# A change to a kernel

A Trainium2 kernel in raw Bass. Each change is traced through the code before it is run; then its result is given, and at the end why.

## The inputs

From the reference program:

~~~python
kernel_name = 'mk_cond_seq_d2_seqx_r4_4ecc62'
~~~

The reference program's inputs, by name, type and shape:

~~~text
x: float32 [16, 256, 256]
cond_1024: float32 [16, 256]
mask_BxS_bf1: bool [16, 256]
L0_cond_w_proj: float32 [512, 256]
L0_cond_b_proj: float32 [512]
L0_cond_rms_weight: float32 [256]
L1_cond_wq: float32 [256, 256]
L1_cond_bq: float32 [256]
L1_cond_wk: float32 [256, 256]
L1_cond_bk: float32 [256]
L1_cond_wv: float32 [256, 256]
L1_cond_bv: float32 [256]
L1_cond_wo: float32 [256, 256]
L1_cond_bo: float32 [256]
L1_cond_ln1_g: float32 [256]
L1_cond_ln1_b: float32 [256]
L1_cond_ada1_w: float32 [256, 512]
L1_cond_ada1_b: float32 [512]
L1_cond_ln2_g: float32 [256]
L1_cond_ln2_b: float32 [256]
L1_cond_ada2_w: float32 [256, 512]
L1_cond_ada2_b: float32 [512]
L1_cond_ff_w1: float32 [256, 1024]
L1_cond_ff_b1: float32 [1024]
L1_cond_ff_w2: float32 [1024, 256]
L1_cond_ff_b2: float32 [256]
~~~

## The kernel

This version passes the check below. Parts that the changes do not touch are left out, as marked.

~~~python
from contextlib import ExitStack
import numpy as np
import concourse.bass as bass
from concourse import mybir
F32 = mybir.dt.float32
F32R = mybir.dt.float32r
U8 = mybir.dt.uint8
ACT = mybir.ActivationFunctionType
ALU = mybir.AluOpType
AX = mybir.AxisListType
P = 128
NB, SEQ, D = 16, 256, 256
NH, HD = 16, 16
FF = 1024
NT = SEQ // P
KD = D // P
MF = FF // P
PAIRS = NH // 2
QUADS = NH // 4
STK = 64
VW = 32
EPS_RMS, EPS_LN, EPS_Q = 1e-6, 1e-5, 1e-5
ROUND = 1.5 * 2.0 ** 23
MASKED = 1e30
V_G, V_B, V_ADA, V_BV, V_F1, V_SPLIT, V_SEL = 0, 4, 8, 16, 18, 26, 27
V_ONE = V_SEL + NB
V_N = V_ONE + 1
R_QK, R_O, R_F, R_N = 0, 2 * D, 3 * D, 4 * D
SETUP_COND = 10
SETUP_WSUM = SETUP_COND + 1
SETUP_WQ = SETUP_WSUM + 2 * KD + 7
SETUP_EMB = SETUP_WQ + 4
SETUP_AFF = SETUP_EMB + 4
SETUP_ALL = SETUP_AFF + 5
PE_CT, PE_SUM, PE_EMB, PE_ADA, PE_BIAS = 1, 2, 3, 4, 5
def build(nc, x_in, cond, cond_t, mask, wproj_t, rows48, vecs, bias_row, rope, ident_in,
          wqkv_in, wo_in, ada1_in, ada2_in, w1_in, w2_in, out):
    with ExitStack() as ctx:
        def sb(name, shape, dt=F32):
            return ctx.enter_context(nc.sbuf_tensor(name, shape, dt))
        def pb(name, shape):
            return ctx.enter_context(nc.psum_tensor(name, shape, F32))
        def sem(name):
            return ctx.enter_context(nc.semaphore(name))
        X = sb("X", [P, NB * NT, D])
# ... lines 46 to 135 left out
        v_done, v_ready, vmask_ready = sem("v_done"), sem("v_ready"), sem("vmask_ready")
        bt_done, rec_ready, on_ready, ont_done, on_f, on_hi, ont_ready = (
            sem(n) for n in ("bt_done", "rec_ready", "on_ready", "ont_done", "on_f", "on_hi", "ont_ready"))
        wo_done, x2_ready = sem("wo_done"), sem("x2_ready")
        bn2_s, mv2_ready, rstd2_s, rstd2_ready, xh2_ready = (sem(n) for n in ("bn2_s", "mv2_ready", "rstd2_s", "rstd2_ready", "xh2_ready"))
        xt2_done, h2_f, h2_hi, h2T_ready, f1_done = (sem(n) for n in ("xt2_done", "h2_f", "h2_hi", "h2T_ready", "f1_done"))
        gelued, g_hi, g_ready, f2_done, y_ready = (sem(n) for n in ("gelued", "g_hi", "g_ready", "f2_done", "y_ready"))
        stored = [sem("stored0"), sem("stored1")]
        def ff_bank(m):
            return (s1, s2)[m // 4][:, m // 2 % 2, m % 2, :]
        def wait(eng, s, value):
            if not isinstance(value, int) or value > 0:
                eng.wait_ge(s, value)
        def pipeline(eng, iteration):
            for b in range(-3, 2):
                iteration(b, b % 2, b // 2)
            with eng.Fori(0, (NB - 5) // 2) as i:
                for u in range(2):
                    iteration(i * 2 + (2 + u), u, i + 1)
            for b in range(2 + (NB - 5) // 2 * 2, NB):
                iteration(b, b % 2, b // 2)
        def live(b):
            return not isinstance(b, int) or 0 <= b < NB
        def first(b):
            return isinstance(b, int) and b == -3
        def last(b):
            return isinstance(b, int) and b == NB - 1
        def feed_forward(eng, iteration):
            for n in range(1, 4):
                iteration(n, n % 2, n // 2)
            with eng.Fori(0, (NB - 5) // 2) as i:
                for u in range(2):
                    iteration(i * 2 + (4 + u), u, i + 2)
            for n in range(4 + (NB - 5) // 2 * 2, NB + 1):
                iteration(n, n % 2, n // 2)
        block = ctx.enter_context(nc.Block())
        def by(s, per, n):
            return lambda batch: (s, batch * per + n)
        USES = [(0, 1, by(stk_ready[1], 4, 1)), (1, 1, by(stk_ready[1], 4, 2)),
# ... lines 175 to 178 left out
                (1, 1, by(mrow_ready, 2, 1)),
                (2, 1, by(v_ready, 1, 1)), (0, -1, by(on_f, 1, 1)),
                (1, 2, by(stk_ready[0], 4, 1)), (2, 2, by(stk_ready[0], 4, 2)),
                (0, 2, by(stk_ready[0], 4, 3)), (1, 2, by(stk_ready[0], 4, 4)),
# ... lines 183 to 186 left out
        def bank(k):
            return mb[USES[k][0]]
        def bank_free(eng, b, k):
            m = USES[k][0]
            while True:
                b, k = (b, k - 1) if k else (b - 1, len(USES) - 1)
                if isinstance(b, int) and b < -3:
                    return
                if USES[k][0] == m and live(b + USES[k][1]):
                    break
            s, value = USES[k][2](b + USES[k][1])
            wait(eng, s, value)
# ... lines 199 to 213 left out
            def load_x(b, par):
                sp.dma_start(X[:, bass.ds(b * NT, NT), :],
                             x_in[bass.ds(b * SEQ, SEQ), :].rearrange("(t p) n -> p t n", p=P)).then_inc(x_loaded[par], 16)
# ... lines 217 to 225 left out
            def maxima_to_stacks(par, u):
                for j in range(2):
                    sp.dma_start(qst[STK * j:STK * j + 1, par, 4 * u:4 * u + 4, :].bitcast(F32),
                                 mrow[32 * u + 4 * j:32 * u + 4 * j + 4, :].bitcast(F32)).then_inc(max_in[u], 16)
            def iteration(b, par, hb):
                if live(b):
                    wait(sp, mrow_ready, 2 * b + 2)
                    maxima_to_stacks(par, 1)
                if live(b) and live(b + 4):
                    wait(sp, x_loaded[par], (hb + 2) * 16)
                    load_x(b + 4, par)
                if live(b + 1):
                    wait(sp, mrow_ready, 2 * b + 3)
                    maxima_to_stacks(1 - par, 0)
            pipeline(sp, iteration)
            def store(n, par, hn):
                if live(n - 1):
                    wait(sp, y_ready, n)
                    sp.dma_start(out[bass.ds((n - 1) * SEQ, SEQ), :].rearrange("(t p) n -> p t n", p=P),
                                 yout[:, 1 - par]).then_inc(stored[1 - par], 16)
# ... lines 246 to 264 left out
            def on_lower(n):
                if live(n):
                    wait(pool, on_hi, n + 1)
                    g.tensor_tensor(onT[:, 1], onf[:], onT[:, 0].bitcast(F32), ALU.subtract).then_inc(ont_ready, 1)
            def iteration(b, par, hb):
                f, s, l = b + 2, b + 1, b + 3
                def inverse_rms():
                    if live(l):
                        wait(pool, squared, l + 1)
                        g.tensor_tensor(ss2[:], ss[:], eps_rms[:], ALU.add).then_inc(rin_s, 1)
                        wait(pool, rin_s, l + 1)
                        wait(pool, scaled, l)
                        g.tensor_tensor(rin[:], ss2[:], neg_half[:, 0:NT], ALU.pow).then_inc(rin_ready, 1)
# ... lines 278 to 285 left out
                def add_bo():
                    if live(f):
                        if isinstance(f, int) and f == 0:
                            pool.wait_ge(bias_ready, 1)
                        wait(pool, xh_ready, f + 1)
                        x1 = X[:, bass.ds(f * NT, NT), :]
                        g.tensor_tensor(x1, x1, bias_sb[:, 0:1, :].to_broadcast([P, NT, D]), ALU.add).then_inc(bo_added, 1)
# ... lines 293 to 297 left out
                def add(t):
                    if live(f):
                        wait(pool, rotated, 2 * f + t + 1)
                        wait(pool, hi_ready, 2 * (f - 1) + t + 1)
                        g.tensor_tensor(qk[:, t, :], rot[:, t, 0, :], rot[:, t, 1, :], ALU.add).then_inc(summed, 1)
# ... lines 303 to 314 left out
                def lower(t):
                    if live(f):
                        wait(pool, hi_ready, 2 * f + t + 1)
                        slots = tok[:, t].rearrange("p a h (s e) -> p a h s e", e=HD)
                        src = qk[:, t, :].rearrange("p (a h e) -> p a h e", a=2, e=HD)
                        g.tensor_tensor(slots[:, 0, :, 3, :], src[:, 0], slots[:, 0, :, 1, :].bitcast(F32), ALU.subtract)
                        g.tensor_tensor(slots[:, 1, :, 2, :], src[:, 1], slots[:, 1, :, 1, :].bitcast(F32), ALU.subtract)
                        g.tensor_copy(slots[:, 1, :, 0, 1:2],
                                      mask_b[:, bass.ds(f, 1), t:t + 1].to_broadcast([P, NH, 1])).then_inc(tok_ready, 1)
# ... lines 324 to 342 left out
            def rstd2(n):
                if live(n):
                    wait(pool, mv2_ready, n + 1)
                    g.tensor_tensor(var2[:], mv[:, :, 1], eps_ln[:], ALU.add).then_inc(rstd2_s, 1)
                    wait(pool, rstd2_s, n + 1)
                    wait(pool, xh2_ready, n)
                    g.tensor_tensor(rstd[:], var2[:], neg_half[:], ALU.pow).then_inc(rstd2_ready, 1)
            def h2_lower(n, par):
                if live(n):
                    wait(pool, h2_hi, n + 1)
                    g.tensor_tensor(hT[:, par, 1], hf[:], hT[:, par, 0].bitcast(F32), ALU.subtract).then_inc(h2T_ready, 1)
            def g_lower(n, par, i):
                if live(n):
                    wait(pool, g_hi, 4 * n + i + 1)
                    m = slice(2 * i, 2 * i + 2)
                    g.tensor_tensor(g_l[:, par, m, :], g_f[i], g_h[:, par, m, :].bitcast(F32), ALU.subtract).then_inc(g_ready, 1)
            def add_b2(n):
                if live(n):
                    wait(pool, xh2_ready, n + 1)
                    x2 = X[:, bass.ds(n * NT, NT), :]
                    g.tensor_tensor(x2, x2, bias_sb[:, 1:2, :].to_broadcast([P, NT, D]), ALU.add).then_inc(b2_added, 1)
            def ff_iteration(n, par, hn):
                rstd2(n + 1)
                g_lower(n, par, 0)
                g_lower(n, par, 1)
                h2_lower(n + 1, 1 - par)
                g_lower(n, par, 2)
                g_lower(n, par, 3)
                add_b2(n)
# ... lines 372 to 381 left out
        def _(act):
            def exp(b, p):
                if live(b):
                    wait(act, s2_done, 8 * b + p + 1)
                    if p % 2 == 0:
                        wait(act, pv_done, 4 * b + p // 2 - 1)
                    nc.scalar.activation(prob[:, (p // 2) % 2, 2 * (p % 2):2 * (p % 2) + 2].rearrange("p j t n -> p (j t n)"),
                                         s2[:].rearrange("p j t n -> p (j t n)"), ACT.Exp,
                                         scale=1.0 / float(np.sqrt(HD))).then_inc(exped, 1)
            def mix_out(b, par, g):
                if live(b):
                    wait(act, pv_done, 4 * b + g + 1)
                    if g == 0:
                        wait(act, bt_done, 2 * (b - 1))
                    nc.scalar.copy(oT[:, par, g, :], po[:, 0:SEQ]).then_inc(ot_ready, 1)
            def stack(n, par, u, w):
                if live(n):
                    t, keys = w // 2, w % 2
                    src = bank((U_STK0, U_STK1)[u][w])[:].rearrange("p (i n) -> p i n", i=4)
                    wait(act, tq_done[u], 4 * n + w + 1)
                    wait(act, s2_done, 8 * (n - 2) + 4 * (u + 1))
                    nc.scalar.copy((qst, kst)[keys][:, par, 4 * u:4 * u + 4, t * P:(t + 1) * P], src).then_inc(stk_ready[u], 1)
            def hi(f, t):
                if live(f):
                    wait(act, summed, 2 * f + t + 1)
                    wait(act, tq_done[1], 4 * (f - 1) + 2 * t + 2)
                    slots = tok[:, t].rearrange("p a h (s e) -> p a h s e", e=HD)
                    src = qk[:, t, :].rearrange("p (a h o e) -> p a h o e", a=2, o=1, e=HD)
                    nc.scalar.copy(slots[:, 0, :, 1:3, :], src[:, 0].to_broadcast([P, NH, 2, HD]))
                    nc.scalar.copy(slots[:, 1, :, 1:4:2, :],
                                   src[:, 1].to_broadcast([P, NH, 2, HD])).then_inc(hi_ready, 1)
            def mix_affine(n):
                if live(n):
                    wait(act, ont_done, n + 1)
                    wait(act, ont_ready, n)
                    for k in range(KD):
                        a = nc.scalar.activation(onf[:, k, :], bank(U_ONT)[:, k * SEQ:(k + 1) * SEQ], ACT.Identity,
                                                 bias=vec[:, V_BV + k:V_BV + k + 1])
                    a.then_inc(on_f, 1)
            def affine2(n, src):
                if live(n):
                    wait(act, xt2_done, n + 1)
                    wait(act, h2T_ready, n)
                    for k in range(KD):
                        a = nc.scalar.activation(hf[:, k, :], src[:, k * SEQ:(k + 1) * SEQ], ACT.Identity,
                                                 bias=aff[:, 1, KD + k, bass.ds(n, 1)], scale=aff[:, 0, KD + k, bass.ds(n, 1)])
                    a.then_inc(h2_f, 1)
            def gelu(n, i):
                if live(n):
                    wait(act, f1_done, 4 * n + i + 1)
                    wait(act, g_ready, 4 * (n - 1) + i + 1)
                    for u in range(2):
                        m = 2 * i + u
                        a = nc.scalar.activation(g_f[i][:, u, :], ff_bank(m), ACT.Gelu, bias=vec[:, V_F1 + m:V_F1 + m + 1])
                    a.then_inc(gelued, 1)
            def ff_iteration(n, par, hn):
                gelu(n, 0)
                gelu(n, 1)
                affine2(n + 1, mb[1])
                gelu(n, 2)
                gelu(n, 3)
# ... lines 443 to 509 left out
        def _(dve):
            v = nc.vector
            count = [0]
            def step(ins):
                count[0] += 1
                ins.then_inc(dve_setup, 1)
                dve.wait_ge(dve_setup, count[0])
# ... lines 517 to 555 left out
            def column(c, n):
                return vec[:, c:c + n].rearrange("p (m o) -> p m o", o=1).to_broadcast([P, n, NB])
# ... lines 558 to 563 left out
            def setup_rest():
                step(v.tensor_copy(brow_h, brow))
                step(v.scalar_tensor_tensor(out=brow_r[:], in0=brow_h.bitcast(F32), scalar=vec[:, V_SPLIT:V_SPLIT + 1], in1=brow,
                                            op0=ALU.mult, op1=ALU.add))
                dve.wait_ge(zeroed, 11)
                step(v.tensor_copy(ones_r[:], vec[:, V_ONE:V_ONE + 1].to_broadcast([P, P])))
                step(v.tensor_copy(mask_f[:], mask_u8[:]))
                step(v.tensor_scalar(mask_b[:], mask_f[:], -1.0, MASKED, ALU.add, ALU.mult))
                assert count[0] == SETUP_ALL
                dve.wait_ge(pool_setup, 3)
            def maxima(s, p):
                if live(s):
                    u, i = p // 4, p % 4
                    wait(dve, s1_done, 8 * s + p + 1)
                    if i == 0:
                        wait(dve, mt_done, 2 * (s - 1) + u + 1)
                    dst = nmax[:, u].rearrange("p t (j i) -> p j t i", i=4)
                    v.tensor_reduce(dst[:, 8 * u:8 * u + 2, :, i:i + 1], s1[:], AX.X, ALU.max, negate=True).then_inc(maxed, 1)
            def maxima_row(n, u):
                if live(n):
                    wait(dve, mt_done, 2 * n + u + 1)
                    wait(dve, max_in[u], 32 * n)
                    v.tensor_copy(mrow[32 * u:32 * u + 8, :], bank((U_MT0, U_MT1)[u])[32 * u:32 * u + 8, 0:SEQ]).then_inc(mrow_ready, 1)
            def rotate(f, t):
                if live(f):
                    src = bank(U_QK[t])[:].rearrange("p (h e) -> p h e", e=HD)
                    swap = bank(U_QK[t])[:].rearrange("p (h i two) -> p h i two", i=HD // 2, two=2)[:, :, :, ::-1]
                    wait(dve, qk_done, 2 * f + t + 1)
                    wait(dve, summed, 2 * (f - 1) + t + 1)
                    v.tensor_tensor(rot[:, t, 0, :].rearrange("p (h e) -> p h e", e=HD), src,
                                    rope_sb[:, 0, t:t + 1, :].to_broadcast([P, 2 * NH, HD]), ALU.mult)
                    v.tensor_tensor(rot[:, t, 1, :].rearrange("p (h i two) -> p h i two", i=HD // 2, two=2), swap,
                                    rope_sb[:, 1, t:t + 1, :].rearrange("p o (i two) -> p o i two", two=2)
                                    .to_broadcast([P, 2 * NH, HD // 2, 2]), ALU.mult).then_inc(rotated, 1)
            def normalise(n, t):
                if live(n):
                    src = bank(U_BT[t])[:].rearrange("p (h e) -> p h e", e=VW)
                    wait(dve, bt_done, 2 * n + t + 1)
                    v.reciprocal(rec[:, t, :], src[:, :, HD]).then_inc(rec_ready, 1)
                    wait(dve, rec_ready, 2 * n + t + 1)
                    wait(dve, ont_done, n)
                    v.tensor_tensor(on[:, t, :].rearrange("p (h e) -> p h e", e=HD), src[:, :, 0:HD],
                                    rec[:, t, :].rearrange("p (h o) -> p h o", o=1).to_broadcast([P, NH, HD]),
                                    ALU.mult).then_inc(on_ready, 1)
            def on_upper(n):
                if live(n):
                    wait(dve, on_f, n + 1)
                    wait(dve, wo_done, n)
                    v.tensor_copy(onT[:, 0], onf[:]).then_inc(on_hi, 1)
            def residual(n):
                if live(n):
                    wait(dve, wo_done, n + 1)
                    wait(dve, bo_added, n + 1)
                    x2 = X[:, bass.ds(n * NT, NT), :]
                    v.tensor_tensor(x2, bank(U_WO)[:].rearrange("p (t n) -> p t n", t=NT), x2, ALU.add).then_inc(x2_ready, 1)
# ... lines 619 to 690 left out
            def h2_upper(n, par):
                if live(n):
                    wait(dve, h2_f, n + 1)
                    wait(dve, f1_done, 4 * (n - 1))
                    v.tensor_copy(hT[:, par, 0], hf[:]).then_inc(h2_hi, 1)
# ... lines 696 to 711 left out
            def g_upper(n, par, i):
                if live(n):
                    if i == 0:
                        wait(dve, f2_done, n - 1)
                    wait(dve, gelued, 4 * n + i + 1)
                    v.tensor_copy(g_h[:, par, 2 * i:2 * i + 2, :], g_f[i]).then_inc(g_hi, 1)
# ... lines 718 to 745 left out
        def _(pe):
            def mm(o, lhs, rhs, start=True, stop=True):
                return nc.tensor.matmul(o, lhs, rhs, start=start, stop=stop, skip_group_check=True)
            def mm3(o, lhs, rhs, start=True, stop=True):
                mm(o, lhs[0], rhs[0], start, False)
                mm(o, lhs[0], rhs[1], False, False)
                return mm(o, lhs[1], rhs[0], False, stop)
# ... lines 753 to 765 left out
                        a = mm(mb[2][0:48, :], cqT[:, k, :], wpq[:, k, :], k == 0, k == KD - 1)
                    a.then_inc(pe_setup, 1)
                for m in range(4):
                    c = (m // KD * 2 + n) * KD + m % KD
                    for k in range(KD):
                        a = mm(po[:, c * NB:(c + 1) * NB], ada_sb[n][:, k, m * P:(m + 1) * P],
                               condT[:, k, :], k == 0, k == KD - 1)
            a.then_inc(pe_setup, 1)
            pe.wait_ge(dve_setup, SETUP_EMB)
            def scores(b, par, p):
                if live(b):
                    if p % 4 == 0:
                        wait(pe, max_in[p // 4], 32 * (b + 1))
                    wait(pe, exped, 8 * b + p)
                    for t in range(NT):
                        for j in range(2):
                            r = slice(STK * j, STK * (j + 1))
                            a = mm(s2[:, j, t, :], kst[r, par, p, t * P:(t + 1) * P], qst[r, par, p, :])
                    a.then_inc(s2_done, 1)
            def scores_for_max(s, par, p):
                if live(s):
                    if isinstance(s, int) and s == 0 and p == 0:
                        pe.wait_ge(bias_ready, 1)
                    if p % 4 == 0:
                        wait(pe, stk_ready[p // 4], 4 * (s + 1))
                    wait(pe, maxed, 8 * s + p)
                    for t in range(NT):
                        for j in range(2):
                            r = slice(STK * j, STK * (j + 1))
                            a = mm(s1[:, j, t, :], qst[r, par, p, t * P:(t + 1) * P], kst[r, par, p, :])
                    a.then_inc(s1_done, 1)
            def mix(b, par, g):
                if live(b):
                    wait(pe, exped, 8 * b + 2 * g + 2)
                    if g == 0:
                        wait(pe, v_ready, b + 1)
                        wait(pe, vmask_ready, b + 1)
                    wait(pe, ot_ready, 4 * b + g)
                    for t in range(NT):
                        for j in range(4):
                            a = mm(po[VW * j:VW * (j + 1), 0:SEQ], val[:, par, t, 4 * g + j, :], prob[:, g % 2, j, t, :],
                                   t == 0, t == NT - 1)
                    a.then_inc(pv_done, 1)
            def stack(b, n, u, w):
                if live(n):
                    t, keys, k = w // 2, w % 2, (U_STK0, U_STK1)[u][w]
                    if u == 0 and keys == 0:
                        wait(pe, tok_ready, 2 * n + t + 1)
                    bank_free(pe, b, k)
                    src = tok[:, t, keys].rearrange("p (i j) s -> p i (j s)", j=2).bitcast(F32)
                    for i in range(4):
                        a = nc.tensor.transpose(bank(k)[:, i * P:(i + 1) * P], src[:, 4 * u + i, :], ident[:])
                    a.then_inc(tq_done[u], 1)
            def maxima_t(b, n, u):
                if live(n):
                    k = (U_MT0, U_MT1)[u]
                    wait(pe, maxed, 8 * n + 4 * (u + 1))
                    bank_free(pe, b, k)
                    for t in range(NT):
                        a = nc.tensor.transpose(bank(k)[:, t * P:(t + 1) * P], nmax[:, u, t, :], ident[:])
                    a.then_inc(mt_done, 1)
            def project_qk(b, f, par, t):
                if live(f):
                    if isinstance(f, int) and f == 0 and t == 0:
                        pe.wait_ge(dve_setup, SETUP_ALL)
                        mm(s1[:, 0].rearrange("p t n -> p (t n)"), ones_r[:], brow_r[:, R_O:R_N]).then_inc(pe_setup, 1)
                        pe.wait_ge(pool_setup, 2)
                    if t == 0:
                        wait(pe, hT_ready, f + 1)
                    bank_free(pe, b, U_QK[t])
                    for k in range(KD):
                        mm3(bank(U_QK[t])[:], [hT[:, par, a, k, t * P:(t + 1) * P] for a in (0, 1)],
                            [wqkv[:, a, k, 0:2 * D] for a in (0, 1)], k == 0, False)
                    mm(bank(U_QK[t])[:], ones_r[:], brow_r[:, R_QK:R_QK + 2 * D], False, True).then_inc(qk_done, 1)
            def project_v(b, s, par):
                if live(s):
                    bank_free(pe, b, U_V)
                    for t in range(NT):
                        for k in range(KD):
                            a = mm3(bank(U_V)[:, t * D:(t + 1) * D], [hT[:, par, a, k, t * P:(t + 1) * P] for a in (0, 1)],
                                    [wqkv[:, a, k, 2 * D:3 * D] for a in (0, 1)], k == 0, k == KD - 1)
                    a.then_inc(v_done, 1)
            def mix_back(b, n, par, t):
                if live(n):
                    wait(pe, ot_ready, 4 * n + 4)
                    bank_free(pe, b, U_BT[t])
                    for g in range(QUADS):
                        a = nc.tensor.transpose(bank(U_BT[t])[:, g * P:(g + 1) * P], oT[:, par, g, t * P:(t + 1) * P], ident[:])
                    a.then_inc(bt_done, 1)
            def mix_t(b, n):
                if live(n):
                    wait(pe, on_ready, 2 * n + 2)
                    bank_free(pe, b, U_ONT)
                    for k in range(KD):
                        for t in range(NT):
                            a = nc.tensor.transpose(bank(U_ONT)[:, k * SEQ + t * P:k * SEQ + (t + 1) * P],
                                                    on[:, t, k * P:(k + 1) * P], ident[:])
                    a.then_inc(ont_done, 1)
            def project_out(b, n):
                if live(n):
                    wait(pe, ont_ready, n + 1)
                    bank_free(pe, b, U_WO)
                    for t in range(NT):
                        o = bank(U_WO)[:, t * D:(t + 1) * D]
                        for k in range(KD):
                            a = mm3(o, [onT[:, a, k, t * P:(t + 1) * P] for a in (0, 1)], [wo[:, a, k, :] for a in (0, 1)],
                                    k == 0, k == KD - 1)
                    a.then_inc(wo_done, 1)
            def rows_ab(b, l):
                if live(l):
                    wait(pe, sel_ready, l + 1)
                    bank_free(pe, b, U_AB)
                    mm(bank(U_AB)[:], sel_b[:], emb_r[:]).then_inc(ab_done, 1)
            def x_t(b, l):
                if live(l):
                    wait(pe, xh_ready, l + 1)
                    bank_free(pe, b, U_XT)
                    for k in range(KD):
                        for t in range(NT):
                            a = nc.tensor.transpose(bank(U_XT)[:, k * SEQ + t * P:k * SEQ + (t + 1) * P],
                                                    xh[:, t, k * P:(k + 1) * P], ident[:])
                    a.then_inc(xt_done, 1)
            def iteration(b, par, hb):
                f, s, l, odd = b + 2, b + 1, b + 3, 1 - par
                def attend(p):
                    scores(b, par, p)
                    scores_for_max(s, odd, p)
                    if p == 0:
                        mix(b - 1, odd, 3)
                    elif p % 2 == 0:
                        mix(b, par, p // 2 - 1)
                    if last(b) and p >= 5 and p < 7:
                        pe.wait_ge(pool_setup, 4)
                        ff1(0, 0, p - 5)
                attend(0)
                stack(b, s, 1, 0)
                stack(b, s, 1, 1)
                attend(1)
                stack(b, s, 1, 2)
                stack(b, s, 1, 3)
                maxima_t(b, b, 1)
                if last(b):
                    x2_t(0, x2_bank0)
                attend(2)
                rows_ab(b, l)
                project_qk(b, f, par, 0)
                mix_back(b, b - 1, odd, 0)
                attend(3)
                project_qk(b, f, par, 1)
                mix_back(b, b - 1, odd, 1)
                attend(4)
                maxima_t(b, s, 0)
                project_v(b, s, odd)
                attend(5)
                mix_t(b, b - 1)
                stack(b, f, 0, 0)
                stack(b, f, 0, 1)
                attend(6)
                stack(b, f, 0, 2)
                stack(b, f, 0, 3)
                attend(7)
                project_out(b, b - 1)
                x_t(b, l)
                if last(b):
                    x2_t(1, mb[1])
            def x2_t(n, dst):
                if live(n):
                    wait(pe, xh2_ready, n + 1)
                    wait(pe, h2_f, n)
                    for k in range(KD):
                        for t in range(NT):
                            a = nc.tensor.transpose(dst[:, k * SEQ + t * P:k * SEQ + (t + 1) * P],
                                                    xh[:, t, k * P:(k + 1) * P], ident[:])
                    a.then_inc(xt2_done, 1)
            def ff1(n, par, i):
                if live(n):
                    if i == 0:
                        wait(pe, h2T_ready, n + 1)
                    wait(pe, gelued, 4 * (n - 1) + i + 1)
                    for m in (2 * i, 2 * i + 1):
                        for k in range(KD):
                            a = mm3(ff_bank(m), [w1[:, a, k, m * P:(m + 1) * P] for a in (0, 1)],
                                    [hT[:, par, a, k, :] for a in (0, 1)], k == 0, k == KD - 1)
                    a.then_inc(f1_done, 1)
            def ff2(n, par, t, half):
                if live(n):
                    if t == 0:
                        wait(pe, g_ready, 4 * n + 2 * half + 2)
                        if half == 0:
                            wait(pe, y_ready, n - 1)
                    o = mb[2 * par][:, t * D:(t + 1) * D]
                    for m in range(4 * half, 4 * half + 4):
                        a = mm3(o, [g[:, par, m, t * P:(t + 1) * P] for g in (g_h, g_l)], [w2[:, a, m, :] for a in (0, 1)],
                                m == 0, m == MF - 1)
                    if half and t:
                        a.then_inc(f2_done, 1)
            def ff_iteration(n, par, hn):
                for i in range(4):
                    ff1(n, par, i)
                    if isinstance(n, int) and n == 1:
                        if i == 0:
                            project_out(NB, NB - 1)
                        elif i == 2:
                            pe.wait_ge(x2_ready, NB)
                    ff2(n - 1, 1 - par, i // 2, i % 2)
                    if i == 1:
                        x2_t(n + 1, mb[1])
            pipeline(pe, iteration)
            mix(NB - 1, 1, 3)
            ff1(0, 0, 2)
            pe.wait_ge(h2_f, 2)
            mix_back(NB, NB - 1, 1, 0)
            mix_back(NB, NB - 1, 1, 1)
            ff1(0, 0, 3)
            mix_t(NB, NB - 1)
            feed_forward(pe, ff_iteration)
def kernel(**inputs):
    import concourse.bacc as _bacc
    from concourse.bass_utils import run_bass_kernel_spmd as _run
    a = {k: np.ascontiguousarray(v) for k, v in inputs.items()}
    def columns(v):
        return v.reshape(-1, P).T
    inv_freq = (np.float32(1.0) / np.float32(10000.0) ** (np.arange(HD // 2, dtype=np.float32) / np.float32(HD // 2))).astype(np.float32)
    freqs = np.arange(SEQ, dtype=np.float32)[:, None] * inv_freq[None, :]
    cos = np.repeat(np.cos(freqs), 2, axis=1)
    sin = np.repeat(np.sin(freqs), 2, axis=1)
    sin[:, ::2] = -sin[:, ::2]
    rope = np.stack([cos, sin]).astype(np.float32).reshape(2, NT, P, HD).transpose(2, 0, 1, 3)
    split = np.zeros((P, 1), np.float32)
    split[32:] = -1.0
    ones = np.zeros((P, 1), np.float32)
    ones[[0, 32]] = 1.0
    select = np.zeros((P, NB), np.float32)
    select[0:NB] = select[32:32 + NB] = np.eye(NB, dtype=np.float32)
    vecs = np.concatenate([columns(a[k]) for k in (
        "L1_cond_ln1_g", "L1_cond_ln2_g", "L1_cond_ln1_b", "L1_cond_ln2_b")] + [
        columns(a[k])[:, c * KD:(c + 1) * KD] for c in range(2) for k in ("L1_cond_ada1_b", "L1_cond_ada2_b")] + [
        columns(a[k]) for k in ("L1_cond_bv", "L1_cond_ff_b1")] + [split, select, ones], axis=1)
    rows = np.concatenate([a["L0_cond_b_proj"], a["L0_cond_rms_weight"]])
    ins = {
        "x": a["x"].reshape(NB * SEQ, D),
        "cond": a["cond_1024"],
        "cond_t": a["cond_1024"].T,
        "mask": a["mask_BxS_bf1"].view(np.uint8).reshape(NB, NT, P).transpose(2, 0, 1),
        "wproj_t": a["L0_cond_w_proj"].T,
        "rows48": np.broadcast_to(rows, (48, rows.size)),
        "vecs": vecs,
        "bias_row": np.concatenate([a["L1_cond_bq"], a["L1_cond_bk"], a["L1_cond_bo"], a["L1_cond_ff_b2"]])[None, :],
        "rope": rope,
        "ident": np.eye(P, dtype=np.float32),
        "wqkv": np.concatenate([a["L1_cond_wq"], a["L1_cond_wk"], a["L1_cond_wv"]], axis=1),
        "wo": a["L1_cond_wo"],
        "ada1": a["L1_cond_ada1_w"],
        "ada2": a["L1_cond_ada2_w"],
        "w1": a["L1_cond_ff_w1"],
        "w2": a["L1_cond_ff_w2"],
    }
    nc = _bacc.Bacc("TRN2", target_bir_lowering=False, num_devices=1)
    arrays, args = {}, []
    for name, v in ins.items():
        arrays[f"in_{name}"] = v = np.ascontiguousarray(v)
        args.append(nc.dram_tensor(f"in_{name}", v.shape, mybir.dt.from_np(v.dtype), kind="ExternalInput").ap())
    args.append(nc.dram_tensor("out_0", (NB * SEQ, D), F32, kind="ExternalOutput").ap())
    build(nc, *args)
    r = _run(nc, [arrays], core_ids=[0])
    return r.results[0]["out_0"].reshape(NB, SEQ, D)
~~~

## The check

Each version is built for the chip and then run in the instruction-level simulator with its race detector on. The run must end, and the outputs must be finite and agree with the reference within bounds. A version can fail by a data race, a semaphore race, a deadlock, NaN or inf, wrong values, a read of memory that it has not written, or a refusal by the build. The simulator fills memory that was never written with NaN and refuses most reads of bytes that still belong to an earlier tile.

## Change 1, to the kernel above

~~~diff
--- before.py
+++ after.py
@@ -964,6 +964,8 @@
                     ff1(n, par, i)
                     if isinstance(n, int) and n == 1:
                         if i == 0:
+                            pe.wait_ge(on_f, NB)
+                        elif i == 1:
                             project_out(NB, NB - 1)
                         elif i == 2:
                             pe.wait_ge(x2_ready, NB)
~~~

### Trace

1. The single hunk is in the PE `ff_iteration`, in the `n == 1` special case. At `i == 0`, `project_out(NB, NB - 1)` gives way to `pe.wait_ge(on_f, NB)`. At `i == 1`, `project_out(NB, NB - 1)` now runs. The `i == 2` arm, `pe.wait_ge(x2_ready, NB)`, stays. Touched are semaphores `on_f`, `ont_ready` and `wo_done`, the bank of `U_WO`, and the order against `ff2(0, 0, ...)`, which writes `mb[0]`.

2. PE order before, for n=1, par=1: ff1(1,1,0), project_out(16,15), ff2(0,0,0,0), ff1(1,1,1), ff2(0,0,0,1), x2_t(2,mb[1]), ff1(1,1,2), wait x2_ready>=16, ff2(0,0,1,0), ff1(1,1,3), ff2(0,0,1,1). After: ff1(1,1,0), wait on_f>=16, ff2(0,0,0,0), ff1(1,1,1), project_out(16,15), ff2(0,0,0,1), x2_t(2,mb[1]), and the rest unchanged. For n=2, the Fori trips and n=16 nothing changes, since the test needs n equal to the int 1.

3. Does ff2(0,0,0,0) overwrite `mb[0]` while it is still being read? Its `o = mb[2 * par][:, t * D:(t + 1) * D]` gives `mb[0]`, columns 0:256. The preceding user is `mix_t(NB, NB - 1)`, whose entry `(0, -1, by(on_f, 1, 1))` names bank 0. ACT reads it in `mix_affine(15)`, with both k activations ahead of `a.then_inc(on_f, 1)`. Previously `wait(pe, ont_ready, n + 1)` with value 16 covered this through on_lower, on_hi and on_f. The new wait on_f>=16 means mix_affine(15) has completed, because ACT is a strict FIFO and the increment is on its last engine instruction. The bank is therefore released before the first write.

4. Can on_f reach 16 at that point? mix_affine(15) needs ont_done 16, given by `mix_t(NB, NB - 1)`, which PE issued before `feed_forward`. It also needs ont_ready 15, from n=14. Neither depends on project_out(15). The increments are one per batch, 0 through 15, so 16 is reached exactly and no further increment follows to confuse the wait.

5. Does project_out now damage the open accumulation in `mb[0]`? After ff2(0,0,0,0) the group has consumed m=0..3, and m=4..7 follow with start false. A start matmul in the same bank would clear its has_written bits, as the Trainium skill's PSUM page says. The `U_WO` entry of `USES` is left out. The passing program runs x2_t(2) into `mb[1]` after project_out and before its x2_ready wait, and likewise ff2(0) into `mb[0]`. With U_WO in bank 0, residual(15) would have been unordered against ff2(0). That leaves bank 1 or 2, likely bank 2, which also fits x2_ready being waited for before ff2(1) writes `mb[2]`. The group in `mb[0]` is untouched, and ff1 writes only `s1`/`s2`.

6. Does project_out have its operands at the later spot? It keeps `wait(pe, ont_ready, n + 1)` and `bank_free`. `onT` is not rewritten, as `on_upper` has no batch 16. `X` is updated only by residual(15) after wo_done 16. The later place moves this in time but not in order, and x2_ready>=16 is still waited for after project_out has been issued.

7. Is there a cycle? PE must now clear ff2(0,0,0,0)'s g_ready>=2 and ff1(1,1,1)'s gelued>=2 before giving wo_done 16. gelued 2 needs f1_done 2, from ff1(0,0,0) and ff1(0,0,1) in the last pipeline iteration. g_ready 2 needs g_hi 2, from `g_upper(0,0,0)` and `g_upper(0,0,1)`, whose printed waits are f2_done -1 (skipped) and gelued. None names wo_done.

8. The remaining cycle would come from DVE program order: residual(15), waiting for wo_done 16, standing ahead of g_upper(0,0,1). The DVE tail is left out (lines 718 to 745), as are the ACT and Pool tails, so this stays open. PE issues ff1(0,0,0) and ff1(0,0,1) long before mix_t(15), so their GELU and split can stand well before residual(15). Nothing printed places them behind it.

9. What of ff2's g and `w2` inputs? g_h and g_l are covered by g_ready>=2. The w2 preparation is left out; the printed `pe.wait_ge(pool_setup, 4)` comes earlier, and its link to w2 is not shown. The second half still waits for g_ready 4, after project_out as before. wait_ge on an existing name is legal, and no space grows.

10. The riskiest new access is ff2(0,0,0,0)'s write of `mb[0]` before project_out, closed by `pe.wait_ge(on_f, NB)`. The residual doubt is a deadlock through the unseen DVE order. The forecast is a pass.

Verdict before the run: it passes the check (chance of passing: 78 in 100).

### Result

The version passed the check.

## Why change 1 passed

A near version failed with a data race:

~~~text
PsumBankConflict: PSUM bank conflict (core 0): PE WRITE(mb0) and the earlier Activation READ(mb0) both use PSUM bank 5, partitions 0-31, and nothing orders them: the earlier instruction is Activation instruction #494 and engine PE is only synchronized with Activation instructions through #490.
Prior Instruction I-1611 : ACT Activation out=[dt.float32@onf_set+256:[[512, 128], [1, 256]]] in=[dt.float32@mb0_set+256:[[512, 128], [1, 256]], dt.float32@vec_set+17:[[44, 128], [1, 1]], 1, 0] func=ActivationFunctionType.Identity  update:S[on_f]++1
[cut]
~~~

From that version to this one:

~~~diff
--- before.py
+++ after.py
@@ -964,5 +964,7 @@
                     ff1(n, par, i)
                     if isinstance(n, int) and n == 1:
-                        if i == 1:
+                        if i == 0:
+                            pe.wait_ge(on_f, NB)
+                        elif i == 1:
                             project_out(NB, NB - 1)
                         elif i == 2:
~~~

The weak place is the first write of `mb[0]` by `ff2(0, 0, 0, 0)`. It follows `mix_t(NB, NB - 1)`, whose result ACT reads in `mix_affine(15)`.

In the starting kernel `project_out(NB, NB - 1)` stood between them. Its `wait(pe, ont_ready, n + 1)` reaches back through `on_lower`, `on_upper` and `on_f` to that read. Once it moves behind this `ff2`, only `pe.wait_ge(on_f, NB)` holds the write back. The increment sits on the second activation of each batch, so 16 means batch 15 has been read, and ACT is strict FIFO (the Trainium skill's PSUM page).

The near version differs only by lacking that wait. Its message names a PE WRITE of mb0 against the Activation READ at `mb0_set+256`, the one carrying `S[on_f]++1`; PE was synchronized only through #490, the read being #494. That PE write is likely `ff2(0, 0, 0, 0)`: its other wait, `g_ready` 2, follows batch 0's GELU work and says nothing of `mix_affine(15)`.

The deciding rule, that PE and ACT need an order on a shared bank and quadrant, comes from the skill page and the message. The pass itself shows no deadlock in the simulator; a chip was not run.

The trace in hindsight. The forecast was right, and step 3 decided it: it found the ACT read of `mb[0]` and the `on_f` wait that closes it. The message confirms the bank and the signalling instruction.

Step 6 is false in "`X` is updated only by residual(15) after wo_done 16": `add_bo` and `add_b2` also write `X`. That does not change the verdict, as `project_out` does not read `X`.

Step 5 inferred bank 2 for `U_WO`, whose entry is left out, from the order of the passing program, and step 8 left the DVE tail open. The pass settles the deadlock doubt of step 8 for the simulator and shows no reported conflict from step 5's bank. The values 16, 2 and 4 and the loop order recount correctly.

To carry over. When a PE call is moved past a write to a PSUM bank, list which cross-engine reads its internal waits had covered, and check that they are still covered before that write, for example by a wait on the reader's own completion semaphore or by one that reaches back to it through other engines.
